# Expert loop: shorter first laps of the load ring, kept pair ids, twelve output buffers, and later weight and residual steps

A Trainium2 kernel in raw Bass, reviewed for correctness before it was run.

## The reference

~~~python
import numpy as np
import jax
import jax.numpy as jnp
def _softmax(x, axis=-1):
    return jax.nn.softmax(x, axis=axis)
def _gelu(x):
    return jax.nn.gelu(x, approximate=True)
def _silu(x):
    return jax.nn.silu(x)
def _sigmoid(x):
    return jax.nn.sigmoid(x)
def _layernorm(x, axis=-1, eps=1e-05):
    m = jnp.mean(x, axis=axis, keepdims=True)
    v = jnp.var(x, axis=axis, keepdims=True)
    return (x - m) / jnp.sqrt(v + eps)
def _scatter_add(tgt, idx, src, axis=0):
    return tgt.at[idx].add(src)
def _segment_sum(src, seg, n):
    return jax.ops.segment_sum(src, seg, n)
kernel_name = 'mk_seq_preln_d1_jaxref_r4_a5176c'
def setup_inputs(seed: int=0):
    np.random.seed(seed)
    _w = jnp.asarray
    def _L0_attn_setup():
        import jax, jax.numpy as jnp
        import numpy as np
        B, CTX, DIMS, HEAD = (8, 1024, 256, 16)
        HD = DIMS // HEAD
        EPS = 1e-05
        THRESH = 0.01
        FACTOR = 0.1
        MAX_IT = 3
        def _ln(x, w):
            m = jnp.mean(x, axis=-1, keepdims=True)
            v = jnp.mean((x - m) ** 2, axis=-1, keepdims=True)
            return (x - m) * jax.lax.rsqrt(v + EPS) * w
        key = jax.random.key(seed)
        ks = jax.random.split(key, 9)
        w = lambda k, shp: jax.random.normal(k, shp, jnp.float32) * 0.02
        return {'x': jax.random.normal(ks[0], (B, CTX, DIMS), jnp.float32), 'qw': w(ks[1], (DIMS, DIMS)), 'qb': jnp.zeros((DIMS,), jnp.float32), 'kw': w(ks[2], (DIMS, DIMS)), 'vw': w(ks[3], (DIMS, DIMS)), 'vb': jnp.zeros((DIMS,), jnp.float32), 'ow': w(ks[4], (DIMS, DIMS)), 'ob': jnp.zeros((DIMS,), jnp.float32), 'lna_w': jnp.ones((DIMS,), jnp.float32), 'lnb_w': jnp.ones((DIMS,), jnp.float32), 'lnc_w': jnp.ones((HD,), jnp.float32), 'lnd_w': jnp.ones((HD,), jnp.float32), 'lqw': w(ks[5], (HD, HD)), 'lqb': jnp.zeros((HD,), jnp.float32), 'lkw': w(ks[6], (HD, HD)), 'lkb': jnp.zeros((HD,), jnp.float32), 'lvw': w(ks[7], (HD, HD)), 'lvb': jnp.zeros((HD,), jnp.float32)}
    _L0_attn_in = _L0_attn_setup()
    def _L0_ffn_setup():
        import jax, jax.numpy as jnp
        import numpy as np
        from jax import lax
        B, S, H = (2, 256, 256)
        I = 128
        E = 32
        TOP_K = 4
        N_GROUP = 4
        TOPK_GROUP = 2
        SCALE = 2.5
        N_SHARED = 2
        SH_I = I * N_SHARED
        def _route(tokens, router_weight, router_bias):
            logits = tokens.astype(jnp.float32) @ router_weight.astype(jnp.float32).T
            scores = jax.nn.sigmoid(logits)
            sfc = scores + router_bias[None, :]
            T = tokens.shape[0]
            grp = sfc.reshape(T, N_GROUP, E // N_GROUP)
            group_scores = lax.top_k(grp, 2)[0].sum(-1)
            _, gidx = lax.top_k(group_scores, TOPK_GROUP)
            gmask = jax.nn.one_hot(gidx, N_GROUP, dtype=sfc.dtype).sum(1)
            smask = jnp.broadcast_to(gmask[:, :, None], (T, N_GROUP, E // N_GROUP)).reshape(T, E)
            tmp = jnp.where(smask > 0, sfc, 0.0)
            _, topk_idx = lax.top_k(tmp, TOP_K)
            topk_w = jnp.take_along_axis(scores, topk_idx, axis=1)
            topk_w = topk_w / (topk_w.sum(-1, keepdims=True) + 1e-20)
            topk_w = topk_w * SCALE
            return (topk_idx, topk_w)
        key = jax.random.key(seed)
        ks = jax.random.split(key, 10)
        std = 0.02
        return {'hidden_states': jax.random.normal(ks[0], (B, S, H), jnp.float32), 'router_weight': jax.random.normal(ks[1], (E, H), jnp.float32) * std, 'router_bias': jnp.zeros((E,), jnp.float32), 'gate_w': jax.random.normal(ks[2], (E, I, H), jnp.float32) * std, 'up_w': jax.random.normal(ks[3], (E, I, H), jnp.float32) * std, 'down_w': jax.random.normal(ks[4], (E, H, I), jnp.float32) * std, 'shared_gate_w': jax.random.normal(ks[5], (SH_I, H), jnp.float32) * std, 'shared_up_w': jax.random.normal(ks[6], (SH_I, H), jnp.float32) * std, 'shared_down_w': jax.random.normal(ks[7], (H, SH_I), jnp.float32) * std}
    _L0_ffn_in = _L0_ffn_setup()
    _d = {'L0_attn_x': _L0_attn_in['x'], 'L0_attn_qw': _L0_attn_in['qw'], 'L0_attn_qb': _L0_attn_in['qb'], 'L0_attn_kw': _L0_attn_in['kw'], 'L0_attn_vw': _L0_attn_in['vw'], 'L0_attn_vb': _L0_attn_in['vb'], 'L0_attn_ow': _L0_attn_in['ow'], 'L0_attn_ob': _L0_attn_in['ob'], 'L0_attn_lna_w': _L0_attn_in['lna_w'], 'L0_attn_lnb_w': _L0_attn_in['lnb_w'], 'L0_attn_lnc_w': _L0_attn_in['lnc_w'], 'L0_attn_lnd_w': _L0_attn_in['lnd_w'], 'L0_attn_lqw': _L0_attn_in['lqw'], 'L0_attn_lqb': _L0_attn_in['lqb'], 'L0_attn_lkw': _L0_attn_in['lkw'], 'L0_attn_lkb': _L0_attn_in['lkb'], 'L0_attn_lvw': _L0_attn_in['lvw'], 'L0_attn_lvb': _L0_attn_in['lvb'], 'L0_ffn_router_weight': _L0_ffn_in['router_weight'], 'L0_ffn_router_bias': _L0_ffn_in['router_bias'], 'L0_ffn_gate_w': _L0_ffn_in['gate_w'], 'L0_ffn_up_w': _L0_ffn_in['up_w'], 'L0_ffn_down_w': _L0_ffn_in['down_w'], 'L0_ffn_shared_gate_w': _L0_ffn_in['shared_gate_w'], 'L0_ffn_shared_up_w': _L0_ffn_in['shared_up_w'], 'L0_ffn_shared_down_w': _L0_ffn_in['shared_down_w']}
    _x0 = _d['L0_attn_x']
    _d['L0_attn_x'] = jax.random.normal(jax.random.fold_in(jax.random.key(seed), 1), (8, 512, 256), dtype=_x0.dtype)
    del _x0
    return _d
def reference(L0_attn_x, L0_attn_qw, L0_attn_qb, L0_attn_kw, L0_attn_vw, L0_attn_vb, L0_attn_ow, L0_attn_ob, L0_attn_lna_w, L0_attn_lnb_w, L0_attn_lnc_w, L0_attn_lnd_w, L0_attn_lqw, L0_attn_lqb, L0_attn_lkw, L0_attn_lkb, L0_attn_lvw, L0_attn_lvb, L0_ffn_router_weight, L0_ffn_router_bias, L0_ffn_gate_w, L0_ffn_up_w, L0_ffn_down_w, L0_ffn_shared_gate_w, L0_ffn_shared_up_w, L0_ffn_shared_down_w):
    def _L0_attn_ref(x, qw, qb, kw, vw, vb, ow, ob, lna_w, lnb_w, lnc_w, lnd_w, lqw, lqb, lkw, lkb, lvw, lvb):
        import jax, jax.numpy as jnp
        import numpy as np
        B, CTX, DIMS, HEAD = (8, 1024, 256, 16)
        HD = DIMS // HEAD
        EPS = 1e-05
        THRESH = 0.01
        FACTOR = 0.1
        MAX_IT = 3
        def _ln(x, w):
            m = jnp.mean(x, axis=-1, keepdims=True)
            v = jnp.mean((x - m) ** 2, axis=-1, keepdims=True)
            return (x - m) * jax.lax.rsqrt(v + EPS) * w
        b, ctx, dims = x.shape
        q = _ln(x, lna_w) @ qw.T + qb
        xb = _ln(x, lnb_w)
        k = xb @ kw.T
        v = xb @ vw.T + vb
        split = lambda t: t.reshape(b, ctx, HEAD, HD).transpose(0, 2, 1, 3)
        query, key_t, value = (split(q), split(k), split(v))
        eff = min(ctx, HEAD)
        kn = _ln(key_t[:, :, :eff, :] @ lkw.T + lkb, lnd_w)
        vi = value[:, :, :eff, :] @ lvw.T + lvb
        scale = 1.0 / np.sqrt(HD)
        def step(qcur):
            qn = _ln(qcur[:, :, :eff, :] @ lqw.T + lqb, lnc_w)
            logits = jnp.einsum('bhqd,bhkd->bhqk', qn, kn) * scale
            attn = jax.nn.softmax(logits, axis=-1) @ vi
            return jnp.zeros_like(qcur).at[:, :, :eff, :].set(attn)
        prev = jnp.zeros_like(query)
        attn_out = jnp.zeros_like(query)
        qcur = query
        done = jnp.asarray(False)
        for it in range(MAX_IT):
            iter_out = step(qcur)
            diff = jnp.mean(jnp.abs(iter_out - prev))
            brk = (diff < THRESH + FACTOR * diff) & jnp.asarray(it > 0) & ~done
            attn_out = jnp.where(done, attn_out, iter_out)
            prev = jnp.where(done, prev, iter_out)
            qcur = jnp.where(done | brk, qcur, qcur + iter_out)
            done = done | brk
        out = attn_out.transpose(0, 2, 1, 3).reshape(b, ctx, dims)
        return out @ ow.T + ob
    def _L0_ffn_ref(hidden_states, router_weight, router_bias, gate_w, up_w, down_w, shared_gate_w, shared_up_w, shared_down_w):
        import jax, jax.numpy as jnp
        import numpy as np
        from jax import lax
        B, S, H = (2, 256, 256)
        I = 128
        E = 32
        TOP_K = 4
        N_GROUP = 4
        TOPK_GROUP = 2
        SCALE = 2.5
        N_SHARED = 2
        SH_I = I * N_SHARED
        def _route(tokens, router_weight, router_bias):
            logits = tokens.astype(jnp.float32) @ router_weight.astype(jnp.float32).T
            scores = jax.nn.sigmoid(logits)
            sfc = scores + router_bias[None, :]
            T = tokens.shape[0]
            grp = sfc.reshape(T, N_GROUP, E // N_GROUP)
            group_scores = lax.top_k(grp, 2)[0].sum(-1)
            _, gidx = lax.top_k(group_scores, TOPK_GROUP)
            gmask = jax.nn.one_hot(gidx, N_GROUP, dtype=sfc.dtype).sum(1)
            smask = jnp.broadcast_to(gmask[:, :, None], (T, N_GROUP, E // N_GROUP)).reshape(T, E)
            tmp = jnp.where(smask > 0, sfc, 0.0)
            _, topk_idx = lax.top_k(tmp, TOP_K)
            topk_w = jnp.take_along_axis(scores, topk_idx, axis=1)
            topk_w = topk_w / (topk_w.sum(-1, keepdims=True) + 1e-20)
            topk_w = topk_w * SCALE
            return (topk_idx, topk_w)
        tokens = hidden_states.reshape(-1, H)
        topk_idx, topk_w = _route(tokens, router_weight, router_bias)
        gate_vals = jax.nn.silu(jnp.einsum('th,eih->tei', tokens, gate_w))
        up_vals = jnp.einsum('th,eih->tei', tokens, up_w)
        hidden_vals = gate_vals * up_vals
        expert_out = jnp.einsum('tei,ehi->teh', hidden_vals, down_w)
        sel = jnp.take_along_axis(expert_out, topk_idx[:, :, None], axis=1)
        mixed = (sel * topk_w[:, :, None].astype(sel.dtype)).sum(1)
        mixed = mixed.reshape(hidden_states.shape)
        sg = jax.nn.silu(jnp.einsum('bsh,ih->bsi', hidden_states, shared_gate_w))
        su = jnp.einsum('bsh,ih->bsi', hidden_states, shared_up_w)
        shared = jnp.einsum('bsi,hi->bsh', sg * su, shared_down_w)
        return mixed + shared
    x = L0_attn_x
    x = x + _L0_attn_ref(_layernorm(x, axis=-1), L0_attn_qw, L0_attn_qb, L0_attn_kw, L0_attn_vw, L0_attn_vb, L0_attn_ow, L0_attn_ob, L0_attn_lna_w, L0_attn_lnb_w, L0_attn_lnc_w, L0_attn_lnd_w, L0_attn_lqw, L0_attn_lqb, L0_attn_lkw, L0_attn_lkb, L0_attn_lvw, L0_attn_lvb)
    x = x + _L0_ffn_ref(_layernorm(x, axis=-1), L0_ffn_router_weight, L0_ffn_router_bias, L0_ffn_gate_w, L0_ffn_up_w, L0_ffn_down_w, L0_ffn_shared_gate_w, L0_ffn_shared_up_w, L0_ffn_shared_down_w)
    return x
_drawn_inputs = setup_inputs
def setup_inputs(seed=0):
    import zlib
    import numpy as np
    out = dict(_drawn_inputs(seed))
    spreads = {'L0_attn_qb': (0.0, 0.8),
     'L0_attn_vb': (0.0, 0.8),
     'L0_attn_ob': (0.0, 0.1),
     'L0_attn_lna_w': (1.0, 0.6),
     'L0_attn_lnb_w': (1.0, 0.6),
     'L0_attn_lnc_w': (1.0, 0.6),
     'L0_attn_lnd_w': (1.0, 0.6),
     'L0_attn_lqb': (0.0, 0.8),
     'L0_attn_lkb': (0.0, 0.8),
     'L0_attn_lvb': (0.0, 0.8),
     'L0_ffn_router_bias': (0.0, 0.509)}
    factors = {'L0_attn_qw': 8.0,
     'L0_attn_kw': 8.0,
     'L0_attn_vw': 8.0,
     'L0_attn_ow': 8.0,
     'L0_attn_lqw': 8.0,
     'L0_attn_lkw': 8.0,
     'L0_attn_lvw': 8.0,
     'L0_ffn_router_weight': 4.558,
     'L0_ffn_gate_w': 3.823,
     'L0_ffn_up_w': 3.774,
     'L0_ffn_down_w': 3.775,
     'L0_ffn_shared_gate_w': 3.385,
     'L0_ffn_shared_up_w': 3.339,
     'L0_ffn_shared_down_w': 3.337}
    for name, (base, spread) in spreads.items():
        noise = np.random.default_rng([zlib.crc32(name.encode()), seed]).standard_normal(out[name].shape)
        drawn = base * np.exp(spread * noise) if base else spread * noise
        out[name] = jnp.asarray(drawn.astype(out[name].dtype))
    for name, factor in factors.items():
        out[name] = (out[name] * factor).astype(out[name].dtype)
    return out
~~~

## The kernel before

This version passed the check below.

Parts that the change does not touch are left out, as marked.

~~~python
import itertools
from contextlib import ExitStack
import numpy as np
import concourse.bass as bass
from concourse import mybir
F32 = mybir.dt.float32
BF16 = mybir.dt.bfloat16
I32 = mybir.dt.int32
U16 = mybir.dt.uint16
U32 = mybir.dt.uint32
ALU = mybir.AluOpType
ACT = mybir.ActivationFunctionType
AX = mybir.AxisListType
P = 128
BATCH, CTX, D = 8, 512, 256
HEADS, HD = 16, 16
ROWS = 16
TOKENS = BATCH * CTX
TT = TOKENS // P
REST = (CTX - ROWS) // ROWS
E, I, TOPK = 32, 128, 4
GROUPS, GSIZE, TOPG = 4, 8, 2
PAIRS = TOKENS * TOPK
KC = D // P
EPS = 1e-5
MASKED = -1e30
ITERATIONS = 3
DIFF_LIMIT, DIFF_FACTOR = 0.01, 0.1
ROUTE_SCALE = 2.5
CAP = TOKENS + P
SPARE = E * CAP
CAP_TILES = CAP // P
USED_MOST = (PAIRS + E * (P - 1)) // P
GROUPS_OF_TILES = [(1, 5), (5, 9), (9, 17), (17, 25), (25, 32)]
PARTS = [(1, 9), (9, 17), (17, 32)]
HALVES = [(0, 16), (16, 32)]
OUT_GROUPS = [(1, 9), (9, 17), (17, 21), (21, 25), (0, 1), (25, 28), (28, 30), (30, 32)]
LOADS = TT - 24
N_CONSTS = 32
MAGIC = float(0x5f3759df)
HUGE = 3e38
FIXED = 137
PART = 11
LATER = [(a, a + PART) for a in range(FIXED, USED_MOST, PART)]
assert LATER[-1][1] == USED_MOST
MOVES = 4
RING = MOVES * TOPK
NARROW = 26
def place_of(u):
    return u % RING
def before_in_place(u):
    return [v for v in range(max(u - RING, 0), u) if place_of(v) == place_of(u)][-1:]
def use_of(u):
    return sum(place_of(v) == place_of(u) for v in range(u + 1))
def move_of(n):
    return n % MOVES if n < NARROW else MOVES // 2 + (n + 1) % (MOVES // 2)
MOVED = [[n for n in range(TT - 1) if move_of(n) == m] for m in range(MOVES)]
ROW = D + 1
PITCH = D + 16
EARLY = 32
assert EARLY <= (PARTS[1][1] - 1) * TOPK - E * (P - 1) // P
OUTS = 8
EIDS = 4
TABLE = 160
BLANKS_AT = [5 + e * (EARLY - 6) // (E - 1) for e in range(E)]
STAGES = [8, 16, 20, 24, TT]
DONE_BY = [(TOPK * P * t + E * (P - 1)) // P for t in STAGES[:-1]]
SUM_AT = [72, 78, 84, 90, 104, 109, 114, 119, 124, 129]
IN_LOOP = 2 * len(SUM_AT)
BEFORE_END = 24
SUM_ORDER = [*range(1, BEFORE_END + 1), 0, *range(BEFORE_END + 1, TT)]
EARLY_LOADS = 5
LOAD_AT = [at + 6 for at in SUM_AT]
assert STAGES[:2] == [PARTS[0][1] - 1, PARTS[1][1] - 1] and STAGES[3] == BEFORE_END and DONE_BY[3] < FIXED
assert all(at - RING + 1 >= DONE_BY[[2 * pair + 2 <= t for t in STAGES].index(True)] for pair, at in enumerate(LOAD_AT))
assert SUM_AT[-1] + TOPK <= FIXED and LOAD_AT[-1] < FIXED
SOON = {TT - 1: 6}
RANK_STEP = 2
STAGE_IN_LOOP = {0: 29, 2: 30, 3: 31}
ADD_IN_LOOP = {3: 13, 6: 14, 7: 15}
ATT_STEPS = 4 + 6 * ITERATIONS - 1 + 2
LOGIT_STEPS = [4 + 6 * it + 2 for it in range(ITERATIONS)]
ROOTS = [1, 1, *GROUPS_OF_TILES[0:3]]
LAST_KEYS = 4 + 6 * (ITERATIONS - 1) + 3
SHARED = TT // 2
SHARE_STEP = 4
ADD_FIRST = 16
FILL_PE = [
    "T0 L0 T1 T2 T3 T4 L1 T5 L2 T6 L3 L4 T7 L5 L6 L7 T8 G0 X0 T9 T10 U0 L8 L9",
    "T11 G1 T12 T13 T14 L10 U1 T15 L11 L12 L13 L14 L15 D0 T16 T17 G2 T18 U2",
    "D1 T19 G3 T20 T21 L16 L17 T22 L18",
    "T23 U3 L19 G4 L20 D2 L21 L22 X1 L23",
    "D3 U4 T24",
    "T25 G5 T26",
    "U5 G6 T27 D4 T28",
    "U6 L24 L25 L26 D5",
    "T29",
    "L27 T30",
    "G7",
    "L28 L29 L30 U7",
    "",
    "G8 U8 D6 D7 G9 X2 U9 G10",
# ... lines 103 to 113 left out
FILL_ACT = [
# ... lines 115 to 141 left out
FILL_DVE = [
# ... lines 143 to 170 left out
LATE_TURNS = 16
LATE_LOGITS = D // E
TABLE_STEP = 13
KEPT_IN_XNT = 12
ROW_PARTS = [("ob", D), ("bias", E), ("lna", D), ("lnb", D), ("lqb", HD), ("lkb", HD), ("lvb", HD), ("lnc", HD),
             ("lnd", HD)]
FIRST_ROWS = D + E
ROW_AT = {}
for _name, _n in ROW_PARTS:
    ROW_AT[_name] = (sum(n for _, n in ROW_PARTS[:len(ROW_AT)]), _n)
ROW_LEN = sum(n for _, n in ROW_PARTS)
# ... lines 182 to 190 left out
def build_program(nc, x, qkvo, gate_up, down, sh_gate_up, sh_down, router, rows, cols, local, out,
                  tokens_dram, pairs_dram):
    ctx = ExitStack()
    with ctx:
        def sb(name, shape, dt=F32):
            return ctx.enter_context(nc.sbuf_tensor(name, shape, dt))
        def sem(name):
            return ctx.enter_context(nc.semaphore(name))
        two_banks = [ctx.enter_context(nc.psum_tensor(f"two_banks{i}", [P, 2, 512], F32)) for i in range(4)]
# ... lines 200 to 205 left out
        slots_dram = nc.dram_tensor("slots_dram", (SPARE + P, PITCH), F32).ap()
# ... lines 207 to 230 left out
        wts = sb("wts", [P, TT, TOPK])
        slot_i = sb("slot_i", [P, TT * TOPK], I32)
        pause = sb("pause", [P, TT * TOPK], BF16)
        pair_ids = sb("pair_ids", [P, TT * TOPK], I32)
        used = sb("used", [1, 4], I32)
        tables = sb("tables", [1, 2, TABLE], I32)
        chunk = sb("chunk", [P, 3, E + 1])
        blank_at = sb("blank_at", [1, E], I32)
        first_slot = sb("first_slot", [P, E])
        next_slot = sb("next_slot", [P, E])
        def row(name):
            a, n = ROW_AT[name]
            return row_sb[:, a:a + n]
        routing = sb("routing", [P, 7 * TT * E])
        scratch = routing[:, 0:4 * TT * E]
        work = routing[:, 4 * TT * E:].rearrange("p (m n) -> p m n", m=3)
        def piece(k, n=1):
            return scratch[:, k * TT * E:(k + n) * TT * E]
        sc3 = piece(0).rearrange("p (t e) -> p t e", e=E)
        sel = piece(1)
        hot_0 = piece(2)[:, 0:E // 2].bitcast(BF16)
        tmp3 = work[:, 0, :].rearrange("p (t e) -> p t e", e=E)
        def att(k, n=1):
            return scratch[:, 2 * TT * E + TT * E // 2 + k * D:2 * TT * E + TT * E // 2 + (k + n) * D]
        work_flat = work[:, :, :].rearrange("p m n -> p (m n)")
        def att_w(k, n=1):
            return work_flat[:, k * D:(k + n) * D]
        load4 = gu_w[:, 0:2 * LOADS].rearrange("p (s e) c i -> p s (e c i)", s=LOADS
                                               ).rearrange("p s (k d) -> p s k d", k=TOPK)
        small = sb("small", [P, 7, TT * GROUPS // 2])
        e_row = sb("e_row", [P, 10, E])
        top8 = sb("top8", [P, TT, 8])
        lower = sb("lower", [P, P], BF16)
        ones_b = sb("ones_b", [P, P], BF16)
        iota_g = sb("iota_g", [P, GROUPS])
        iota_u = sb("iota_u", [P, 2])
        ecol = sb("ecol", [P, 8])
        loopb = sb("loopb", [P, 26 * D])
        def lb(k, n=1):
            return loopb[:, k * D:(k + n) * D]
        xg = lb(0, 17)[:, 0:RING * PITCH].rearrange("p (r d) -> p r d", d=PITCH)
        more = work[:, 1:3, :].rearrange("p a n -> p (a n)")
        yb = [more[:, k * D:(k + 1) * D] for k in range(OUTS)]
        silu = att(0).rearrange("p (r n) -> p r n", r=2)
        hid = att(1).rearrange("p (r n) -> p r n", r=2)
        xT = att(3, 2).rearrange("p (r c t) -> p r c t", r=2, c=KC)
        early4 = [flat.rearrange("p (k d) -> p k d", k=TOPK) for flat in (piece(0), sel, work[:, 0, :], lb(17, 4), lb(21, 4))]
        assert len(early4) == EARLY_LOADS
        pair_silu = lb(17, 2)
        pair_kept_in = [xnT[:, 2 * j:2 * j + 2].rearrange("p n c t -> p (n c t)") for j in range(KEPT_IN_XNT)] + [
            att_w(0, 2), att_w(2, 2), lb(24, 2), lb(17)]
        xnT_0 = att(2).rearrange("p (c t) -> p c t", c=KC)
        pair_hid_0 = lb(18).rearrange("p (m t) -> p m t", m=2)
        xg_last = lb(19, 5)[:, 0:TOPK * PITCH].rearrange("p (r d) -> p r d", d=PITCH)
        pair_hid = lb(19, 4).rearrange("p (m t) -> p m t", m=2)
        table_out = sb("table_out", [P, 16])
        att_mem = dn_w[:, 0:16, :].rearrange("p e d -> p (e d)")
        att_mem_b = dn_w[:, 16:18, :].rearrange("p e d -> p (e d)")
# ... lines 289 to 309 left out
        dsum = sb("dsum", [P, 4])
        stop_i = sb("stop_i", [P, 1], I32)
        att_x_in = sem("att_x_in")
        x_in = [sem(f"x_in{g}") for g in range(len(GROUPS_OF_TILES))]
        ob_in = sem("ob_in")
        router_in = sem("router_in")
# ... lines 316 to 336 left out
        diff_summed = sem("diff_summed")
        dve_seq = sem("dve_seq")
        scores_done = sem("scores_done")
        hot_ready = sem("hot_ready")
        rank_done = sem("rank_done")
        blanks_known = sem("blanks_known")
        spare_made = sem("spare_made")
        slots_ready = sem("slots_ready")
        staged = sem("staged")
        moved = [sem(f"moved{r}") for r in range(RING)]
        moved_last = sem("moved_last")
        ecol_ready = sem("ecol_ready")
        table_turned = sem("table_turned")
        tables_ready = sem("tables_ready")
        xg_in = [sem(f"xg_in{r}") for r in range(RING)]
        scattered = [sem(f"scattered{k}") for k in range(OUTS)]
        x_turned = sem("x_turned")
        xT_ready = sem("xT_ready")
        gu_done = sem("gu_done")
        silu_done = sem("silu_done")
        hid_ready = sem("hid_ready")
        weights_staged = sem("weights_staged")
        y_done = sem("y_done")
        y_ready = sem("y_ready")
        gate_done = sem("gate_done")
        up_done = sem("up_done")
        pair_silu_done = sem("pair_silu_done")
        pair_hid_ready = sem("pair_hid_ready")
        pair_y_done = sem("pair_y_done")
        pair_kept = sem("pair_kept")
        pair_added = sem("pair_added")
# ... lines 368 to 375 left out
        diff_ps = bank[1][:, D:D + 1]
        early_turn_ps = [bank[0 if n % 2 == 0 and n < LATE_TURNS else 7][:, 0:D].rearrange("p (c t) -> p c t", c=KC)
                         for n in range(TT)]
        logit_ps = [bank[4], bank[5]]
# ... lines 380 to 392 left out
        pair_y_0_ps = bank[5][:, 0:D]
        def y_ps(u):
            return bank[6 + u % 2][:, 0:D]
        x_rest = x[:, ROWS:CTX, :].rearrange("b (q j) d -> q b (j d)", j=REST)
# ... lines 397 to 401 left out
        def _(sp):
# ... lines 403 to 420 left out
            for e in (slice(0, 6), slice(16, 18)):
                sp.dma_start(dn_w[:, e], down[:, e]).then_inc(dn_in[0], 16)
            sp.wait_ge(slots_ready, len(PARTS))
            for m in range(2):
                e = slice(8 * m, 8 * m + 8)
# ... lines 426 to 432 left out
            for e, units, added in ((slice(22, 24), 8, 8), (slice(24, 26), 10, 10), (slice(28, 30), 14, 10),
# ... lines 434 to 436 left out
                sp.dma_start(gu_w[:, e], gate_up[:, e]).then_inc(gu_in[1], 16)
            sp.wait_ge(norm_ready, len(GROUPS_OF_TILES) + 1)
            sp.dma_start(dn_w[:, 6:8], down[:, 6:8]).then_inc(dn_in[0], 16)
            sp.wait_ge(spare_made, 16)
            blanks_at = {}
            def make_blank(e):
# ... lines 443 to 445 left out
                if first not in blanks_at:
                    _, blanks_at[first] = nc.values_load_multi_w_load_instructions(
                        blank_at[0:1, first:first + EIDS], engines=(mybir.EngineType.SP,), min_val=0, max_val=SPARE - P,
                        skip_runtime_bounds_check_because="a slot of an expert that is followed by P or more rows of its own")
                sp.dma_start(slots_dram[bass.ds(blanks_at[first][e % EIDS], P), :], blank[:, :]).then_inc(blanked, 16)
            rows_at = {}
            def load_row(u):
                first = u // EIDS * EIDS
                if first not in rows_at:
                    _, rows_at[first] = nc.values_load_multi_w_load_instructions(
                        tables[0:1, 1, first:first + EIDS], engines=(mybir.EngineType.SP,), min_val=0,
                        max_val=SPARE, skip_runtime_bounds_check_because="clamped to the spare rows where the table is made")
                return rows_at[first][u % EIDS]
            def load_tile(u):
                r = place_of(u)
                for v in before_in_place(u):
                    sp.wait_ge(x_turned, v + 1)
                    sp.wait_ge(scattered[v % OUTS], 16 * (v // OUTS + 1))
                if not before_in_place(u):
                    sp.wait_ge(moved[r], 16 * len(MOVED[r // TOPK]))
                sp.dma_start(xg[:, r, 0:ROW], slots_dram[bass.ds(load_row(u), P), 0:ROW]).then_inc(xg_in[r], 16)
            def store(a, b):
                if a == 0:
                    sp.dma_start(out[:, 0:ROWS, :], x_sb[:, 0, :]).then_inc(stored, 16)
                else:
                    sp.dma_start(out_rest[:, :, (a - 1) * D:(b - 1) * D],
                                 x_sb[:, a:b, :].rearrange("p j d -> p (j d)")).then_inc(stored, 16)
            def load_rows(q):
                if q == 0:
                    sp.wait_ge(hid_ready, 14 + 2 * (3 * TOPK + 2) + 1)
                    sp.wait_ge(pair_added, SHARED + 1)
                if q < BEFORE_END:
                    if q >= EARLY_LOADS:
                        sp.wait_ge(tile_summed, q - EARLY_LOADS + 1)
                    sp.dma_start(early4[q % EARLY_LOADS].rearrange("p k d -> p (k d)"), pair_tiles[:, SUM_ORDER[q], :]
                                 ).then_inc(early_in[q % EARLY_LOADS], 16)
                else:
                    sp.dma_start(load4[:, q - BEFORE_END].rearrange("p k d -> p (k d)"), pair_tiles[:, SUM_ORDER[q], :]
                                 ).then_inc(pairs_in[q - BEFORE_END], 16)
            sp.wait_ge(tables_ready, 1)
            last = PARTS[1][1] - 2
            for n in range(last - MOVES + 1, last + 1):
                for k in range(TOPK):
                    sp.wait_ge(moved[move_of(n) * TOPK + k], 16 * (MOVED[move_of(n)].index(n) + 1))
            for u in range(FIXED):
                if u == EARLY:
                    sp.wait_ge(moved_last, 16 * TOPK)
                    sp.wait_ge(tables_ready, 2)
                    sp.wait_ge(blanked, 16 * E)
                load_tile(u)
                for e in range(E):
                    if BLANKS_AT[e] == u:
                        make_blank(e)
                if u in LOAD_AT:
                    load_rows(2 * LOAD_AT.index(u))
                    load_rows(2 * LOAD_AT.index(u) + 1)
                if u == LOAD_AT[4]:
                    sp.wait_ge(tile_summed, 8)
                    store(*OUT_GROUPS[0])
            sp.wait_ge(tile_summed, 16)
            store(*OUT_GROUPS[1])
            for k in range(OUTS):
                sp.wait_ge(scattered[k], 16 * len(range(k, DONE_BY[3], OUTS)))
            for q in range(IN_LOOP, BEFORE_END):
                load_rows(q)
            sp.wait_ge(tile_summed, IN_LOOP)
            store(*OUT_GROUPS[2])
            def part(a, b):
                rows_at.clear()
                for u in range(a, b):
                    load_tile(u)
            slots = sp.value_load(used[0:1, 0:1], min_val=0, max_val=USED_MOST)
            used_parts(sp, slots, part)
            sp.wait_ge(parts_scattered, 1)
            for k in range(OUTS):
                sp.wait_ge(scattered[k], 16 * len(range(k, FIXED, OUTS)))
            for q in range(BEFORE_END, TT):
                load_rows(q)
            for a, b in OUT_GROUPS[3:]:
                sp.wait_ge(tile_summed, SUM_ORDER.index(b - 1) + 1)
                store(a, b)
            sp.wait_ge(stored, 16 * len(OUT_GROUPS))
        @block.gpsimd
        def _(pool):
            made = [0]
            def const(ins):
                made[0] += 1
                ins.then_inc(consts_made, 1)
                pool.wait_ge(consts_made, made[0])
            const(pool.memset(half[:, :], -0.5))
            const(pool.memset(xg[:, :, ROW:], 0.0))
            const(pool.memset(ident[:, :], 0.0))
            const(pool.affine_select(ident[:, :], ident[:, :], [[-1, P]], ALU.not_equal, 1.0, base=0,
                                     channel_multiplier=1))
            rstds = [0]
            def inverse_root(what):
                rstds[0] += 1
                pool.wait_ge(var_ready, rstds[0])
                a, b = (0, 1) if what == 1 else what
                pool.tensor_tensor(rstd[:, a:b], var_e[:, a:b], half[:, a:b], ALU.pow).then_inc(rstd_ready, 1)
            const(pool.memset(ones_f[:, :], 1.0))
# ... lines 547 to 554 left out
            pool.wait_ge(blank_made, 1)
            pool.iota(blank[:, D:ROW].bitcast(I32), [[0, 1]], base=PAIRS, channel_multiplier=0).then_inc(blank_made, 1)
            inverse_root(ROOTS[0])
            inverse_root(ROOTS[1])
# ... lines 559 to 583 left out
            def move(n):
                t = (n + 1) % TT
                if t == 0:
                    pool.wait_ge(slots_ready, len(PARTS) + 1)
                else:
                    pool.wait_ge(slots_ready, 1 + [a <= t < b for a, b in PARTS].index(True))
                pool.wait_ge(staged, 2 * n + 2)
                if n >= NARROW:
                    for k in range(TOPK):
                        pool.wait_ge(moved[move_of(n - MOVES) * TOPK + k], 16 * (MOVED[move_of(n - MOVES)].index(n - MOVES) + 1))
                for k in range(TOPK):
                    r = move_of(n) * TOPK + k
                    at = t * TOPK + k
                    pool.indirect_dma_start(out=slots_dram,
                                            out_offset=bass.IndirectOffsetOnAxis(ap=slot_i[:, at:at + 1], axis=0),
                                            in_=xg[:, r, :] if n < TT - 1 else xg_last[:, k, :], in_offset=None
                                            ).then_inc(moved[r] if n < TT - 1 else moved_last, 16)
                    pool.memset(pause[:, n * TOPK + k:n * TOPK + k + 1], 0.0)
            def scatter(u):
                pool.wait_ge(y_ready, u + 1)
                pool.indirect_dma_start(out=pairs_dram,
                                        out_offset=bass.IndirectOffsetOnAxis(
                                            ap=xg[:, place_of(u), D:ROW].bitcast(I32), axis=0),
                                        in_=yb[u % OUTS], in_offset=None, bounds_check=PAIRS - 1,
                                        oob_is_err=False).then_inc(scattered[u % OUTS], 16)
            for n in range(TT):
                for u in range(SOON.get(n - 1, 0), SOON.get(n, 0)):
                    scatter(u)
                move(n)
            for u in range(SOON[TT - 1], FIXED):
                scatter(u)
            pool.wait_ge(tables_ready, 2)
            slots = pool.value_load(used[0:1, 0:1], min_val=0, max_val=USED_MOST)
            def part(a, b):
                for u in range(a, b):
                    scatter(u)
                for k in range(OUTS):
                    pool.wait_ge(scattered[k], 16 * len(range(k, b, OUTS)))
            used_parts(pool, slots, part)
            pool.sem_inc(parts_scattered, 1)
        @block.scalar
        def _(act):
            act.dma_start(col_sb[:, :], cols).then_inc(attw_in, 16)
            act.dma_start(local_sb[:, :, :], local).then_inc(attw_in, 16)
            def normalise(n):
                t = tile_order[n]
                for g, (a, b) in enumerate([*GROUPS_OF_TILES, (0, 1)]):
                    if t == a:
                        act.wait_ge(norm_ready, g + 1)
                if t == 0:
                    act.activation(at_d, x_sb[:, 0, :], ACT.Identity, bias=shift[:, 0:1], scale=rstd[:, 0:1]
                                   ).then_inc(xn_ready, 1)
                    return
                if n >= 4:
                    act.wait_ge(xn_turned, n - 3)
                act.activation(xn[:, n % 4, :], x_sb[:, t, :], ACT.Identity, bias=shift[:, t:t + 1],
                               scale=rstd[:, t:t + 1]).then_inc(xn_ready, 1)
            def keep_turned(n):
                act.wait_ge(xn_turned, n + 1)
                act.activation(xnT[:, n] if n < TT - 1 else xnT_0, early_turn_ps[n], ACT.Copy).then_inc(xnT_ready, 1)
            def scores(a, b, ps):
                act.activation(sc3[:, a:b, :], ps.rearrange("p (t e) -> p t e", e=E), ACT.Sigmoid
# ... lines 646 to 651 left out
            def stage(n):
# ... lines 653 to 655 left out
                r = move_of(n) * TOPK
                rows_of = xg[:, r:r + TOPK] if n < TT - 1 else xg_last
                if n < TT - 1:
                    for k in range(TOPK):
                        wait_if(act, moved[r + k], 16 * MOVED[move_of(n)].index(n))
                else:
                    act.wait_ge(pair_y_done, SHARED)
                act.activation(rows_of[:, :, 0:D], x_sb[:, t, :].unsqueeze(1).to_broadcast([P, TOPK, D]),
                               ACT.Identity, bias=shift[:, t:t + 1], scale=rstd[:, t:t + 1]).then_inc(staged, 1)
                act.activation(rows_of[:, :, D:ROW].rearrange("p r a -> p (r a)").bitcast(I32),
                               pair_ids[:, t * TOPK:(t + 1) * TOPK], ACT.Copy).then_inc(staged, 1)
            def work(step):
                for kind, j in fill(FILL_ACT, step):
                    if kind == "T":
# ... lines 670 to 679 left out
                    elif kind == "C":
# ... lines 681 to 684 left out
                        else:
                            act.wait_ge(logits_done, b - 1 if j < len(PARTS) else TT)
                            scores(a, b, logit_0_ps if a == 0 else logit_ps[j][:, 0:(b - a) * E])
                    elif kind == "Z":
# ... lines 689 to 696 left out
                    elif kind == "D":
                        act.wait_ge(pair_y_done, j + 1)
                        n = D if j == SHARED - 1 else 2 * D
                        act.activation(pair_kept_in[j], pair_y_ps.rearrange("p i d -> p (i d)")[:, 0:n], ACT.Copy
                                       ).then_inc(pair_kept, 1)
                    elif kind == "E":
# ... lines 703 to 708 left out
            for step in range(ATT_STEPS):
                work(step)
                if step + 1 in LOGIT_STEPS:
                    act.wait_ge(att_pe, step + 1)
                    act.activation(at_T[:, :, :].rearrange("p c t -> p (c t)"), att_ps[1][:, 0:D], ACT.Copy
                                   ).then_inc(att_ready, 1)
                if step - 1 in LOGIT_STEPS:
                    act.wait_ge(att_pe, step + 1)
                    act.activation(probT[:, :, :].rearrange("p j t -> p (j t)"), att_ps[3][:, :], ACT.Copy
                                   ).then_inc(att_ready, 1)
            work(ATT_STEPS)
            def keep_x(u):
                act.wait_ge(x_turned, u + 1)
                if u >= 2:
                    act.wait_ge(gu_done, u - 1)
                act.activation(xT[:, u % 2], turn_ps[u % 2], ACT.Copy).then_inc(xT_ready, 1)
            def gate(u):
                act.wait_ge(gu_done, u + 1)
                wait_if(act, hid_ready, u - 1)
                act.activation(silu[:, u % 2, 0:I], bank[2 + u % 2][:, 0:I], ACT.Silu).then_inc(silu_done, 1)
            def keep_y(u):
                act.wait_ge(y_done, u + 1)
                wait_if(act, scattered[u % OUTS], 16 * (u // OUTS))
                act.activation(yb[u % OUTS], y_ps(u), ACT.Copy).then_inc(y_ready, 1)
            def part(a, b):
                keep_x(a)
                keep_x(a + 1)
                for u in range(a, b):
                    if u in STAGE_IN_LOOP:
                        stage(STAGE_IN_LOOP[u])
                    gate(u)
                    if u > a:
                        keep_y(u - 1)
                    if u + 2 < b:
                        keep_x(u + 2)
                    if u == SHARE_STEP:
                        act.wait_ge(gate_done, SHARED + 1)
                        act.activation(pair_hid_0.rearrange("p m t -> p (m t)"), gate_0_ps, ACT.Silu
                                       ).then_inc(pair_silu_done, 1)
                keep_y(b - 1)
            part(0, FIXED)
            act.wait_ge(tables_ready, 2)
            slots = act.value_load(used[0:1, 0:1], min_val=0, max_val=USED_MOST)
            used_parts(act, slots, part)
        @block.tensor
        def _(pe):
            pe.wait_ge(consts_made, 4)
            turned = [0]
            def turn(n):
# ... lines 758 to 762 left out
                elif n >= 2:
                    pe.wait_ge(xnT_ready, n - 1)
                src = xn[:, n % 4, :] if n < TT - 1 else at_d
                for c in range(KC):
                    ins = pe.transpose(early_turn_ps[n][:, c, :], src[:, c * P:(c + 1) * P], ident[:, :])
                ins.then_inc(xn_turned, 1)
            def logits(n, o):
                pe.wait_ge(xnT_ready, n + 1)
                for c in range(KC):
                    ins = pe.matmul(o, xnT[:, n, c, :] if n < TT - 1 else xnT_0[:, c, :], rt_w[:, c, :], start=(c == 0), stop=(c == KC - 1),
                                    skip_group_check=True)
                ins.then_inc(logits_done, 1)
# ... lines 775 to 786 left out
            def rank(part):
# ... lines 788 to 807 left out
                ins.then_inc(rank_done, 1)
            def gate_or_up(i, weights, o):
                q, m = divmod(i, 2)
                n = wide(i)
# ... lines 812 to 823 left out
            def down_of_first():
# ... lines 825 to 827 left out
                ins.then_inc(pair_y_done, 1)
            def work(step):
                for kind, j in fill(FILL_PE, step):
                    if kind == "T":
# ... lines 832 to 951 left out
            def turn_x(u):
                pe.wait_ge(xg_in[place_of(u)], 16 * use_of(u))
                wait_if(pe, xT_ready, u - 1)
                for c in range(KC):
                    ins = pe.transpose(turn_ps[u % 2][:, c, :], xg[:, place_of(u), c * P:(c + 1) * P], ident[:, :])
                ins.then_inc(x_turned, 1)
            def gate_up_of(u):
# ... lines 959 to 962 left out
                elif u == 1:
                    pe.wait_ge(pair_hid_ready, SHARED)
                wait_if(pe, hid_ready, u - 1)
                for m in range(2):
                    for c in range(KC):
# ... lines 968 to 970 left out
            def down_of(u, eid):
                pe.wait_ge(hid_ready, u + 1)
                if u == 0:
                    pe.wait_ge(dn_in[0], 64)
                    pe.wait_ge(dn_in[1], 16)
                    pe.wait_ge(pair_kept, SHARED)
                elif u >= 2:
                    pe.wait_ge(y_ready, u - 1)
                w = dn_w[:, bass.ds(eid, 1), :].rearrange("p a d -> p (a d)")
                ins = pe.matmul(y_ps(u), hid[:, u % 2, 0:P], w, start=True, stop=True)
# ... lines 981 to 1017 left out
        def _(dve):
# ... lines 1019 to 1058 left out
            def chosen(a, b, nth, work):
                n = b - a
                TG = n * GROUPS
# ... lines 1062 to 1274 left out
            def add_pair(j):
# ... lines 1276 to 1280 left out
                else:
                    dve.tensor_tensor(x_sb[:, TT - 1, :], x_sb[:, TT - 1, :], pair_kept_in[j], ALU.add).then_inc(pair_added, 1)
            def work(step):
                for kind, j in fill(FILL_DVE, step):
                    if kind == "N":
# ... lines 1286 to 1355 left out
            from_pe()
            def heads(ap):
                return ap.rearrange("p (h d) -> p h d", d=HD)
            def per_head(ap):
                return ap.unsqueeze(2).to_broadcast([P, HEADS, HD])
            def per_dim(ap):
                return ap.unsqueeze(1).to_broadcast([P, HEADS, HD])
            def head_roots():
# ... lines 1364 to 1384 left out
            prob3 = prob.rearrange("p (h k) -> p h k", k=32)
            def per_row(ap):
                return ap.unsqueeze(2).to_broadcast([P, HEADS, 32])
            def difference():
# ... lines 1389 to 1444 left out
            sum4 = small[:, 6, 0:TT]
            def weights(part):
                h, part = divmod(part, 3 * TOPK + 2)
                a, b = HALVES[h]
# ... lines 1449 to 1464 left out
            def hidden(u):
                dve.wait_ge(silu_done, u + 1)
                wait_if(dve, y_done, u - 1)
                dve.tensor_tensor(hid[:, u % 2, 0:I], silu[:, u % 2, 0:I], bank[2 + u % 2][:, I:2 * I], ALU.mult
                                  ).then_inc(hid_ready, 1)
            def add_rows(q, k):
                t = SUM_ORDER[q]
# ... lines 1472 to 1475 left out
                if k == 0:
                    dve.wait_ge(arrived, 16 * nth)
                else:
                    dve.wait_ge(added, q // 2 * 2 * (TOPK - 1) + 2 * (k - 1) + q % 2 + 1)
                ins = dve.scalar_tensor_tensor(x_sb[:, t, :], row_of, wts[:, t, k:k + 1], x_sb[:, t, :], ALU.mult, ALU.add)
                if k < TOPK - 1:
                    ins.then_inc(added, 1)
                else:
                    ins.then_inc(tile_summed, 1)
            def part(a, end):
                ids = {}
                def stage_weights(u):
                    first = u // EIDS * EIDS
                    if first not in ids:
                        if first == 0:
                            dve.wait_ge(tables_ready, 1)
                        elif first == EARLY:
                            dve.wait_ge(tables_ready, 2)
                        _, ids[first] = nc.values_load_multi_w_load_instructions(
# ... lines 1495 to 1504 left out
                                    ).then_inc(weights_staged, 1)
                stage_weights(a)
                stage_weights(a + 1)
                late = late_table()
                for u in range(a, end):
                    if u == RANK_STEP + 1:
                        next_of(3)
                        next_of(3)
                    if RANK_STEP + 1 <= u <= RANK_STEP + 6:
                        next(late, None)
                    if u == TABLE_STEP:
                        keep_late_table()
                    if u in ADD_IN_LOOP:
                        add_pair(ADD_IN_LOOP[u])
                    hidden(u)
                    if u + 2 < end:
                        stage_weights(u + 2)
                    if u == SHARE_STEP + 1:
                        dve.wait_ge(pair_silu_done, SHARED + 1)
                        dve.wait_ge(up_done, SHARED + 1)
                        dve.tensor_tensor(pair_hid_0.rearrange("p m t -> p (m t)"), pair_hid_0.rearrange("p m t -> p (m t)"),
                                          up_0_ps, ALU.mult).then_inc(pair_hid_ready, 1)
                    elif u == ADD_FIRST:
                        dve.wait_ge(pair_y_done, SHARED + 1)
                        dve.wait_ge(staged, 2 * TT)
                        dve.tensor_tensor(x_sb[:, 0, :], x_sb[:, 0, :], pair_y_0_ps, ALU.add).then_inc(pair_added, 1)
                    if 14 <= u < 14 + 2 * (3 * TOPK + 2):
                        weights(u - 14)
                    for pair, at in enumerate(SUM_AT):
                        if at <= u < at + TOPK:
                            for q in (2 * pair, 2 * pair + 1):
                                add_rows(q, u - at)
            part(0, FIXED)
            slots = dve.value_load(used[0:1, 0:1], min_val=0, max_val=USED_MOST)
            used_parts(dve, slots, part)
            for pair in range(IN_LOOP // 2, TT // 2):
                for k in range(TOPK):
                    for q in (2 * pair, 2 * pair + 1):
                        add_rows(q, k)
def kernel(**inputs):
    import concourse.bacc as bacc
    from concourse.bass_utils import run_bass_kernel_spmd
    a = {n.replace("L0_attn_", "").replace("L0_ffn_", ""): np.asarray(v) for n, v in inputs.items()}
    def chunked(w):
        w = w.reshape(*w.shape[:-2], -1, P, w.shape[-1])
        return np.ascontiguousarray(np.moveaxis(w, -2, 0))
    gate_up = np.concatenate([a["gate_w"], a["up_w"]], axis=1).transpose(0, 2, 1)
    shared = np.concatenate([a["shared_gate_w"].reshape(2, I, D), a["shared_up_w"].reshape(2, I, D)],
                            axis=1).transpose(0, 2, 1)
    wide = {"lna": "lna_w", "lnb": "lnb_w", "lnc": "lnc_w", "lnd": "lnd_w", "bias": "router_bias"}
    arrays = {
# ... lines 1556 to 1564 left out
        "in_local": np.ascontiguousarray(
            np.stack([np.tile(a[n].T, (P // HD, 1)) for n in ("lqw", "lkw", "lvw")], axis=1)),
    }
    nc = bacc.Bacc("TRN2", target_bir_lowering=False, num_devices=1)
    args = [nc.dram_tensor(n, v.shape, mybir.dt.from_np(v.dtype), kind="ExternalInput").ap()
            for n, v in arrays.items()]
    out = nc.dram_tensor("out", (BATCH, CTX, D), F32, kind="ExternalOutput").ap()
    tokens_dram = nc.dram_tensor("tokens_dram", (TOKENS, D), F32).ap()
    pairs_dram = nc.dram_tensor("pairs_dram", (PAIRS, D), F32).ap()
# ... lines 1574 to 1577 left out
~~~

## The change

The first 24 expert tiles now run through ring places 0 to 7 alone, so loading goes on while places 8 to 15 still serve the last token moves. To free a place early, the vector engine copies each tile's pair ids into `kept_ids`, and the scatter takes its offsets from there. A place is then free once the tile is transposed and its ids are kept. Four more output buffers in `work[:, 0]` let the first 24 results queue behind the moves, and the routing-weight work that needs that memory moves to step 36.

~~~diff
--- before.py
+++ after.py
@@ -45,10 +45,11 @@
 assert LATER[-1][1] == USED_MOST
 MOVES = 4
 RING = MOVES * TOPK
 NARROW = 26
+FIRST_LAPS = RING + RING // 2
 def place_of(u):
-    return u % RING
+    return u % (RING // 2) if u < FIRST_LAPS else u % RING
 def before_in_place(u):
     return [v for v in range(max(u - RING, 0), u) if place_of(v) == place_of(u)][-1:]
 def use_of(u):
     return sum(place_of(v) == place_of(u) for v in range(u + 1))
@@ -59,11 +60,16 @@
 PITCH = D + 16
 EARLY = 32
 assert EARLY <= (PARTS[1][1] - 1) * TOPK - E * (P - 1) // P
 OUTS = 8
+WIDE_OUTS = 12
+def out_of(u):
+    return u % WIDE_OUTS if u < 2 * WIDE_OUTS else u % OUTS
+def outs_used(k, n):
+    return sum(out_of(u) == k for u in range(n))
 EIDS = 4
 TABLE = 160
-BLANKS_AT = [5 + e * (EARLY - 6) // (E - 1) for e in range(E)]
+BLANKS_AT = [10 + e * (EARLY - 11) // (E - 1) for e in range(E)]
 STAGES = [8, 16, 20, 24, TT]
 DONE_BY = [(TOPK * P * t + E * (P - 1)) // P for t in STAGES[:-1]]
 SUM_AT = [72, 78, 84, 90, 104, 109, 114, 119, 124, 129]
 IN_LOOP = 2 * len(SUM_AT)
@@ -73,19 +79,20 @@
 LOAD_AT = [at + 6 for at in SUM_AT]
 assert STAGES[:2] == [PARTS[0][1] - 1, PARTS[1][1] - 1] and STAGES[3] == BEFORE_END and DONE_BY[3] < FIXED
 assert all(at - RING + 1 >= DONE_BY[[2 * pair + 2 <= t for t in STAGES].index(True)] for pair, at in enumerate(LOAD_AT))
 assert SUM_AT[-1] + TOPK <= FIXED and LOAD_AT[-1] < FIXED
-SOON = {TT - 1: 6}
+SOON = {TT - 2: 2, TT - 1: 7}
 RANK_STEP = 2
-STAGE_IN_LOOP = {0: 29, 2: 30, 3: 31}
-ADD_IN_LOOP = {3: 13, 6: 14, 7: 15}
+STAGE_IN_LOOP = {2: 29, 5: 30, 6: 31}
+ADD_IN_LOOP = {6: 13, 14: 14, 15: 15}
+WEIGHTS_FROM = 36
 ATT_STEPS = 4 + 6 * ITERATIONS - 1 + 2
 LOGIT_STEPS = [4 + 6 * it + 2 for it in range(ITERATIONS)]
 ROOTS = [1, 1, *GROUPS_OF_TILES[0:3]]
 LAST_KEYS = 4 + 6 * (ITERATIONS - 1) + 3
 SHARED = TT // 2
 SHARE_STEP = 4
-ADD_FIRST = 16
+ADD_FIRST = 18
 FILL_PE = [
     "T0 L0 T1 T2 T3 T4 L1 T5 L2 T6 L3 L4 T7 L5 L6 L7 T8 G0 X0 T9 T10 U0 L8 L9",
     "T11 G1 T12 T13 T14 L10 U1 T15 L11 L12 L13 L14 L15 D0 T16 T17 G2 T18 U2",
     "D1 T19 G3 T20 T21 L16 L17 T22 L18",
@@ -269,9 +276,11 @@
         def lb(k, n=1):
             return loopb[:, k * D:(k + n) * D]
         xg = lb(0, 17)[:, 0:RING * PITCH].rearrange("p (r d) -> p r d", d=PITCH)
         more = work[:, 1:3, :].rearrange("p a n -> p (a n)")
-        yb = [more[:, k * D:(k + 1) * D] for k in range(OUTS)]
+        yb = [more[:, k * D:(k + 1) * D] for k in range(OUTS)] + [
+            work[:, 0, k * D:(k + 1) * D] for k in range(WIDE_OUTS - OUTS)]
+        kept_ids = stats[:, :, :].rearrange("p t a -> p (t a)").bitcast(I32)
         silu = att(0).rearrange("p (r n) -> p r n", r=2)
         hid = att(1).rearrange("p (r n) -> p r n", r=2)
         xT = att(3, 2).rearrange("p (r c t) -> p r c t", r=2, c=KC)
         early4 = [flat.rearrange("p (k d) -> p k d", k=TOPK) for flat in (piece(0), sel, work[:, 0, :], lb(17, 4), lb(21, 4))]
@@ -348,9 +357,10 @@
         ecol_ready = sem("ecol_ready")
         table_turned = sem("table_turned")
         tables_ready = sem("tables_ready")
         xg_in = [sem(f"xg_in{r}") for r in range(RING)]
-        scattered = [sem(f"scattered{k}") for k in range(OUTS)]
+        scattered = [sem(f"scattered{k}") for k in range(WIDE_OUTS)]
+        ids_kept = sem("ids_kept")
         x_turned = sem("x_turned")
         xT_ready = sem("xT_ready")
         gu_done = sem("gu_done")
         silu_done = sem("silu_done")
@@ -459,9 +469,12 @@
             def load_tile(u):
                 r = place_of(u)
                 for v in before_in_place(u):
                     sp.wait_ge(x_turned, v + 1)
-                    sp.wait_ge(scattered[v % OUTS], 16 * (v // OUTS + 1))
+                    if v < FIRST_LAPS:
+                        sp.wait_ge(ids_kept, v + 1)
+                    else:
+                        sp.wait_ge(scattered[out_of(v)], 16 * outs_used(out_of(v), v + 1))
                 if not before_in_place(u):
                     sp.wait_ge(moved[r], 16 * len(MOVED[r // TOPK]))
                 sp.dma_start(xg[:, r, 0:ROW], slots_dram[bass.ds(load_row(u), P), 0:ROW]).then_inc(xg_in[r], 16)
             def store(a, b):
@@ -471,9 +484,11 @@
                     sp.dma_start(out_rest[:, :, (a - 1) * D:(b - 1) * D],
                                  x_sb[:, a:b, :].rearrange("p j d -> p (j d)")).then_inc(stored, 16)
             def load_rows(q):
                 if q == 0:
-                    sp.wait_ge(hid_ready, 14 + 2 * (3 * TOPK + 2) + 1)
+                    sp.wait_ge(hid_ready, WEIGHTS_FROM + 2 * (3 * TOPK + 2) + 1)
+                    for k in range(WIDE_OUTS):
+                        sp.wait_ge(scattered[k], 16 * outs_used(k, 2 * WIDE_OUTS))
                     sp.wait_ge(pair_added, SHARED + 1)
                 if q < BEFORE_END:
                     if q >= EARLY_LOADS:
                         sp.wait_ge(tile_summed, q - EARLY_LOADS + 1)
@@ -504,9 +519,9 @@
                     store(*OUT_GROUPS[0])
             sp.wait_ge(tile_summed, 16)
             store(*OUT_GROUPS[1])
             for k in range(OUTS):
-                sp.wait_ge(scattered[k], 16 * len(range(k, DONE_BY[3], OUTS)))
+                sp.wait_ge(scattered[k], 16 * outs_used(k, DONE_BY[3]))
             for q in range(IN_LOOP, BEFORE_END):
                 load_rows(q)
             sp.wait_ge(tile_summed, IN_LOOP)
             store(*OUT_GROUPS[2])
@@ -517,9 +532,9 @@
             slots = sp.value_load(used[0:1, 0:1], min_val=0, max_val=USED_MOST)
             used_parts(sp, slots, part)
             sp.wait_ge(parts_scattered, 1)
             for k in range(OUTS):
-                sp.wait_ge(scattered[k], 16 * len(range(k, FIXED, OUTS)))
+                sp.wait_ge(scattered[k], 16 * outs_used(k, FIXED))
             for q in range(BEFORE_END, TT):
                 load_rows(q)
             for a, b in OUT_GROUPS[3:]:
                 sp.wait_ge(tile_summed, SUM_ORDER.index(b - 1) + 1)
@@ -602,11 +617,12 @@
             def scatter(u):
                 pool.wait_ge(y_ready, u + 1)
                 pool.indirect_dma_start(out=pairs_dram,
                                         out_offset=bass.IndirectOffsetOnAxis(
-                                            ap=xg[:, place_of(u), D:ROW].bitcast(I32), axis=0),
-                                        in_=yb[u % OUTS], in_offset=None, bounds_check=PAIRS - 1,
-                                        oob_is_err=False).then_inc(scattered[u % OUTS], 16)
+                                            ap=(kept_ids[:, u:u + 1] if u < FIRST_LAPS else
+                                                xg[:, place_of(u), D:ROW].bitcast(I32)), axis=0),
+                                        in_=yb[out_of(u)], in_offset=None, bounds_check=PAIRS - 1,
+                                        oob_is_err=False).then_inc(scattered[out_of(u)], 16)
             for n in range(TT):
                 for u in range(SOON.get(n - 1, 0), SOON.get(n, 0)):
                     scatter(u)
                 move(n)
@@ -617,9 +633,9 @@
             def part(a, b):
                 for u in range(a, b):
                     scatter(u)
                 for k in range(OUTS):
-                    pool.wait_ge(scattered[k], 16 * len(range(k, b, OUTS)))
+                    pool.wait_ge(scattered[k], 16 * outs_used(k, b))
             used_parts(pool, slots, part)
             pool.sem_inc(parts_scattered, 1)
         @block.scalar
         def _(act):
@@ -727,10 +743,10 @@
                 wait_if(act, hid_ready, u - 1)
                 act.activation(silu[:, u % 2, 0:I], bank[2 + u % 2][:, 0:I], ACT.Silu).then_inc(silu_done, 1)
             def keep_y(u):
                 act.wait_ge(y_done, u + 1)
-                wait_if(act, scattered[u % OUTS], 16 * (u // OUTS))
-                act.activation(yb[u % OUTS], y_ps(u), ACT.Copy).then_inc(y_ready, 1)
+                wait_if(act, scattered[out_of(u)], 16 * outs_used(out_of(u), u))
+                act.activation(yb[out_of(u)], y_ps(u), ACT.Copy).then_inc(y_ready, 1)
             def part(a, b):
                 keep_x(a)
                 keep_x(a + 1)
                 for u in range(a, b):
@@ -1516,8 +1532,11 @@
                         keep_late_table()
                     if u in ADD_IN_LOOP:
                         add_pair(ADD_IN_LOOP[u])
                     hidden(u)
+                    if u < FIRST_LAPS:
+                        dve.wait_ge(xg_in[place_of(u)], 16 * use_of(u))
+                        dve.tensor_copy(kept_ids[:, u:u + 1], xg[:, place_of(u), D:ROW].bitcast(I32)).then_inc(ids_kept, 1)
                     if u + 2 < end:
                         stage_weights(u + 2)
                     if u == SHARE_STEP + 1:
                         dve.wait_ge(pair_silu_done, SHARED + 1)
@@ -1527,10 +1546,13 @@
                     elif u == ADD_FIRST:
                         dve.wait_ge(pair_y_done, SHARED + 1)
                         dve.wait_ge(staged, 2 * TT)
                         dve.tensor_tensor(x_sb[:, 0, :], x_sb[:, 0, :], pair_y_0_ps, ALU.add).then_inc(pair_added, 1)
-                    if 14 <= u < 14 + 2 * (3 * TOPK + 2):
-                        weights(u - 14)
+                    if u == WEIGHTS_FROM:
+                        for k in range(OUTS, WIDE_OUTS):
+                            dve.wait_ge(scattered[k], 16 * outs_used(k, u))
+                    if WEIGHTS_FROM <= u < WEIGHTS_FROM + 2 * (3 * TOPK + 2):
+                        weights(u - WEIGHTS_FROM)
                     for pair, at in enumerate(SUM_AT):
                         if at <= u < at + TOPK:
                             for q in (2 * pair, 2 * pair + 1):
                                 add_rows(q, u - at)
~~~

## The check

The check is the build for the chip, then a run in the instruction-level simulator with its race detector on. The run must end, and the outputs must be finite and agree with the reference within bounds. The ways it can end:

A. it passes
B. a data race: two accesses to the same memory (SBUF, PSUM or DRAM) that nothing orders, a PSUM bank conflict among them
C. a semaphore race: a wait that different increments can meet, or an increment or clear that is not ordered with a wait and can change what the wait sees
D. deadlock or hang: instructions wait on each other for ever, whether the build finds the cycle, the simulator stops, or the run times out
E. NaN or inf turns up in an output or on the way
F. wrong values: finite, but they differ from the reference by more than the check allows
G. a read of memory that was never written or still holds another tile's data, or an access out of bounds
H. the build refuses the kernel: no space, an operand or instruction that the hardware rules do not allow, or a check of the builder such as low-precision accumulation
I. the chip stops the program with an error

## The review, before the run

**Ids in `kept_ids`: least trust.** The vector engine writes column u, and Pool's `scatter(u)` reads it as its DMA offsets. The only wait inside `scatter(u)` before that read is `pool.wait_ge(y_ready, u + 1)`.

Traced backwards:
- `y_ready` u+1 comes from `keep_y(u)`, which waits for `y_done` u+1.
- `y_done` comes from `down_of(u)`, which waits for `hid_ready` u+1.
- `hid_ready` is raised by `hidden(u)`.

On the vector queue the copy stands after `hidden(u)`, so none of this chain covers it. `ids_kept` is raised by the copy, but only SP waits for it, in `load_tile(u + 8)` and the like.

Other paths into `keep_y(u)`:
- ACT runs `gate(u + 1)` first. That needs `gate_up_of(u + 1)`, and so presumably `stage_weights(u + 1)`, which is issued in vector step u-1. This covers copy u-1 only.
- `keep_x(u + 2)` needs load u+2, which waits for `ids_kept` u-5 at most.
- `stage_weights(u + 2)` follows copy u, but it feeds `gate_up_of(u + 2)`. The tensor loop is left out. If it mirrors ACT's order, `down_of(u)` precedes that matmul. Only the reverse order would close the gap.

Engines synchronise only through semaphores (the Trainium skill, "Trainium Architecture — The Big Picture"). In time the copy very likely finishes first, because a matmul, an ACT copy and a Pool wait lie between. The values would then be right, but the write and the offset read are unordered. `scatter(0)` is already exposed. A `pool.wait_ge(ids_kept, u + 1)`, or the copy placed before `hidden(u)`, would order them.

**Ring places.** u = 0..23 use places 0..7 three times, 24..31 use 8..15, and 32 returns to place 0.
- `before_in_place` gives 8→0, 16→8, 24→none, 32→16, 40→24.
- `use_of` gives place 0 the counts 1, 2, 3, 4 at u = 0, 8, 16, 32.
- A reload waits for `x_turned` and `ids_kept` of the old tile, so both readers of `xg_in` have passed. Safe.
- Loads 24..31 wait for every move through their place. Safe.
- From tile 24 on, ids stay in `xg` and the reload waits for the scatter. Safe.

**Outputs.** Buffers 0..11 serve u = 0..23, then 0..7.
- `keep_y(12)` waits for 16 on buffer 0, `keep_y(24)` for 32, `keep_y(32)` for 48. `outs_used` matches each count, and each buffer has one scatter in flight.
- Buffers 8..11 end at 32, which is what step 36 and `load_rows(0)` wait for. Safe.

**`work[:, 0]`.** It also holds kept pairs 12 and 13, routing scratch and an early load buffer.
- `add_pair(13)` is at step 6 and the last late-table step at 8, both before `hidden(8)`. `keep_y(8)` comes after `hidden(8)`. Safe.
- Weights run in steps 36..63. `load_rows(0)` waits for `hid_ready` 65, so step 63 is over, and sums start at 72. Safe.
- Moving `add_pair(13)` past some late-table steps assumes those steps do not use this scratch. Their body is left out.

**`stats` as storage.** Only 24 columns are needed. Its earlier use looks like normalisation ahead of the loop, though its declaration is not shown. Ids reach 16384, exact through the fp32 path (the Trainium skill, "VectorE: DVE Perf Modes").

**Progress.** Moves and scatters now interleave as 29, scatters 0 and 1, 30, scatters 2 to 6, 31.
- Stages 29, 30 and 31 sit at ACT steps 2, 5 and 6.
- `keep_y` does not wait for a scatter before u = 12, so ACT reaches those stages. `scatter(6)` needs ACT step 7 only.
- Blanks start at load 10, after the loads vector step 3 needs, and end at 31, before the wait at 32. No cycle found.

**Residual adds.** Pairs 14 and 15 are added at steps 14 and 15, and tile 0 at 18, after `staged` 64. `load_rows(0)` still waits for 17 additions. Safe.

**Semaphores.** Five more are declared; the total is not fully visible but looks below the 256 on the core, of which some are reserved.

A 0.18, B 0.70, C 0.02, D 0.02, E 0.01, F 0.03, G 0.02, H 0.01, I 0.01
Forecast: B

## The result

The version failed with a data race.

~~~text
RaceCondition: Single-core race (core 0)
READ(stats) without proper synchronization with prior op WRITE(stats) which is DVE instruction #525, but this READ is only synchronized with DVE instructions through #524.
Prior Instruction I-10298 : DVE TensorCopy wait:S[xg_in0]>=16 out=[dt.int32@stats_set:[[192, 128], [1, 1]]] in=[dt.int32@loopb_set+256:[[6656, 128], [1, 1]]]  update:S[ids_kept]++1
Current Instruction I-2590 :  PL DMACopy out=[dt.float32@pairs_dram_set:[[256, 16384], [1, 256]]] in=[dt.float32@routing_set+5120:[[7168, 128], [1, 256]], dt.int32@stats_set:[[192, 128], [1, 1]], R[Pool_val_16383_2588]] queue=qPoolDynamic mode=Copy oob_is_err=False cce_op=AluOpType.bypass single_packet=False ant_dge_precooked=False  update:S[scattered0]+=16
~~~

## The repair

A later version passed the same check. Against the failing version:

~~~diff
--- before.py
+++ after.py
@@ -610,18 +610,20 @@
                     r = move_of(n) * TOPK + k
                     at = t * TOPK + k
                     pool.indirect_dma_start(out=slots_dram,
                                             out_offset=bass.IndirectOffsetOnAxis(ap=slot_i[:, at:at + 1], axis=0),
                                             in_=xg[:, r, :] if n < TT - 1 else xg_last[:, k, :], in_offset=None
                                             ).then_inc(moved[r] if n < TT - 1 else moved_last, 16)
                     pool.memset(pause[:, n * TOPK + k:n * TOPK + k + 1], 0.0)
             def scatter(u):
                 pool.wait_ge(y_ready, u + 1)
+                if u < FIRST_LAPS:
+                    pool.wait_ge(ids_kept, u + 1)
                 pool.indirect_dma_start(out=pairs_dram,
                                         out_offset=bass.IndirectOffsetOnAxis(
                                             ap=(kept_ids[:, u:u + 1] if u < FIRST_LAPS else
                                                 xg[:, place_of(u), D:ROW].bitcast(I32)), axis=0),
                                         in_=yb[out_of(u)], in_offset=None, bounds_check=PAIRS - 1,
                                         oob_is_err=False).then_inc(scattered[out_of(u)], 16)
             for n in range(TT):
                 for u in range(SOON.get(n - 1, 0), SOON.get(n, 0)):
                     scatter(u)
~~~

## Why

**Which trip the message names.** The prior instruction is a vector `TensorCopy` that waits for `S[xg_in0]>=16`, writes column 0 of `stats`, and raises `ids_kept`. `kept_ids` is a view of `stats`, and 16 on `xg_in0` is the first load into place 0, so this is the new copy for u = 0.

The current instruction is a Pool DMA whose data input is `routing_set+5120`. `work` starts at 4·TT·E = 4096, and its second third starts at 5120, which is `yb[0]`. The offset input is `stats` column 0. So it is `scatter(0)`.

**Cause.** The change gave the scatter a new operand, `kept_ids[:, u:u + 1] if u < FIRST_LAPS`, with a new writer, the vector engine. The wait in front of it stayed `pool.wait_ge(y_ready, u + 1)`.

For u = 0 that wait leads back as follows:
- `keep_y(0)` waits for `y_done` 1.
- `down_of(0)` waits for `hid_ready` 1.
- `hidden(0)` raises `hid_ready`.

The copy stands directly after the call `hidden(u)` on the vector queue. The chain therefore covers vector work up to and including `hidden(0)`, and not the instruction behind it. This matches the message: the read is ordered "through #524" and the write is #525. That #524 is `hidden(0)`'s multiply follows from code order; the message does not name it.

**Why the old version was ordered.** There the offsets were read from `xg`, which the load writes. `turn_x(u)` waits for that load on `xg_in`, and the result depends on the turned tile. `y_ready` therefore implied that the ids had arrived. The new copy is off that path. `ids_kept` did count the copies, but only SP waited for it, in `load_tile`. That protects `xg` from being reloaded too early and does nothing for Pool's read.

**The repair.** It adds `if u < FIRST_LAPS:` and `pool.wait_ge(ids_kept, u + 1)` in `scatter`. The vector engine raises `ids_kept` once per tile, in order, from u = 0, so the value u + 1 means that copy u has completed. Each of the 24 columns is written once by these copies, so no later copy overwrites one.

The condition matches the one that selects `kept_ids`. Later tiles still read `xg` and need no new wait. This is a true ordering on the producer's own completion, so it cures the race and does not merely hide it. Both lines of the repair are needed, and it contains nothing else.

The new wait passed the check. In code order the copy for u follows `hidden(u)`, which the scatter already depends on, and waits only for a load that tile u needed anyway.

**Not settled.** The message shows u = 0 only. The same lines serve u = 1 to 23. Some of those may be covered by other waits, such as `staged` in `move(30)`, but the tensor engine's loop is left out, so this is not counted.

## On a chip

The order is missing on a chip too: engines meet only through semaphores (the Trainium skill, "Trainium Architecture — The Big Picture"), and the code had none between this write and this read. In practice the copy comes right after `hidden(u)`, while the scatter waits for a matmul and an ACT copy, so the ids would probably land first. If they did not, the scatter would use old `stats` bits as row numbers, and rows would be dropped by the bounds check or written to the wrong place (not run).

## The review in hindsight

The review was right about the letter, the buffer and the missing wait. The deciding step was tracing `y_ready` backwards to `hidden(u)` and then noting that "On the vector queue the copy stands after `hidden(u)`, so none of this chain covers it." It also saw that only SP waited for `ids_kept`, picked `scatter(0)` as already exposed, and named the wait that the repair adds.

One point it left open was whether the tensor engine might issue `gate_up_of(u + 2)` before `down_of(u)`, which would have closed the gap through `stage_weights(u + 2)`. The message settles for u = 0 that the gap was not closed: the read was ordered only through #524. Its other proposal, placing the copy before `hidden(u)`, is not run.

## What to carry to other kernels

When an operand moves to a copy made by another engine, trace the reader's existing wait back again to the new writer. A wait that reaches the instruction just before the copy on the same queue does not reach the copy. When a new semaphore counts such a copy, list every later writer of the copy's source and every reader of its destination: here the reload of the source waited for it and the consumer of the destination did not.
